# A change to a kernel

A Trainium2 kernel in raw Bass. Each change is traced through the code before it is run; then its result is given, and at the end why.

## The inputs

From the reference program:

~~~python
kernel_name = 'mk_sandwich_d1_jaxref_r4_f955a5'
~~~

The reference program's inputs, by name, type and shape:

~~~text
L0_attn_x: float32 [4, 1024, 256]
L0_attn_Wq: float32 [256, 512]
L0_attn_bq: float32 [512]
L0_attn_Wk: float32 [256, 512]
L0_attn_bk: float32 [512]
L0_attn_Wv: float32 [256, 512]
L0_attn_bv: float32 [512]
L0_attn_Wo: float32 [512, 256]
L0_attn_bo: float32 [256]
L0_attn_alpha: float32 [8, 64]
L0_attn_aug_param: float32 [1, 8, 64]
L0_attn_ln_scale: float32 [256]
L0_attn_ln_bias: float32 [256]
L0_ffn_slot_query: float32 [1, 16, 256]
L0_ffn_d_Wq: float32 [256, 256]
L0_ffn_d_Wk: float32 [256, 256]
L0_ffn_d_Wv: float32 [256, 256]
L0_ffn_d_Wo: float32 [256, 256]
L0_ffn_d_bq: float32 [256]
L0_ffn_d_bk: float32 [256]
L0_ffn_d_bv: float32 [256]
L0_ffn_d_bo: float32 [256]
L0_ffn_c_Wq: float32 [256, 256]
L0_ffn_c_Wk: float32 [256, 256]
L0_ffn_c_Wv: float32 [256, 256]
L0_ffn_c_Wo: float32 [256, 256]
L0_ffn_c_bq: float32 [256]
L0_ffn_c_bk: float32 [256]
L0_ffn_c_bv: float32 [256]
L0_ffn_c_bo: float32 [256]
L0_ffn_e_ln_g: float32 [16, 256]
L0_ffn_e_ln_b: float32 [16, 256]
L0_ffn_e_W1: float32 [16, 256, 1024]
L0_ffn_e_b1: float32 [16, 1024]
L0_ffn_e_Wg: float32 [16, 256, 1024]
L0_ffn_e_bg: float32 [16, 1024]
L0_ffn_e_W2: float32 [16, 1024, 256]
L0_ffn_e_b2: float32 [16, 256]
~~~

## The kernel

This version passes the check below. Parts that the changes do not touch are left out, as marked.

~~~python
import concourse.bass as bass
from concourse import mybir
from contextlib import ExitStack
F32 = mybir.dt.float32
F32R = mybir.dt.float32r
ALU = mybir.AluOpType
ACT = mybir.ActivationFunctionType
X = mybir.AxisListType.X
P = 128
B, S, D = 4, 1024, 256
KC = D // P
INNER, HEADS = 512, 8
CH = INNER // P
T = 512
TJ = T // P
HALVES = S // T
# ... lines 17 to 24 left out
RING = 3
# ... lines 26 to 50 left out
class Unit:
    def __init__(self, b, h):
        self.b, self.h, self.n = b, h, b * HALVES + h
    def next(self):
        return Unit(self.b, 1) if self.h == 0 else Unit(self.b + 1, 0)
    def prev(self):
        return Unit(self.b, 0) if self.h == 1 else Unit(self.b - 1, 1)
def build(nc, a, out):
    ctx = ExitStack()
    with ctx:
# ... lines 61 to 64 left out
        x1_dram = nc.dram_tensor("x1_scratch", (B, HALVES, P, TJ, D), F32).ap()
# ... lines 66 to 102 left out
        x, x_res = x_pair[:, 0], x_pair[:, 1]
# ... lines 104 to 114 left out
        xn2 = sb("xn2", [P, HALVES * TJ, D])
# ... lines 116 to 127 left out
        mv3 = sb("mv3", [P, TJ, 2])
        mv4 = sb("mv4", [P, TJ, 2])
        r1 = sb("r1", [P, 2, TJ])
        r2 = sb("r2", [P, 2, TJ])
        r3 = sb("r3", [P, 2, TJ])
        r4 = sb("r4", [P, 2, TJ])
# ... lines 134 to 142 left out
        ring = sb("ring", [P, RING, GROUP, 1024])
# ... lines 144 to 187 left out
        qh_in = late.rearrange("p (h m s) -> p h m s", h=2 * HALVES, m=HM)[:, 0:HALVES]
        x1_in = late2.rearrange("p (h j d) -> p h j d", h=2 * HALVES, d=D)[:, 0:HALVES]
# ... lines 190 to 200 left out
        x_in, xr_in = sem("x_in"), sem("xr_in")
# ... lines 202 to 204 left out
        piece_in = [sem(f"piece_in{i}") for i in range(RING)]
        qh_back = [sem("qh_back0"), sem("qh_back1")]
        x1_back = [sem("x1_back0"), sem("x1_back1")]
        consts_made, sel_split, tanh_alpha, rates_made = sem("consts_made"), sem("sel_split"), sem("tanh_alpha"), sem("rates_made")
        w_hi_made, w_lo_made, rows_hi, rows_lo, rows_zero, rows_twice = (
            sem("w_hi_made"), sem("w_lo_made"), sem("rows_hi"), sem("rows_lo"), sem("rows_zero"), sem("rows_twice"))
        fold_pe, fold_dve, m_hi_made, m_lo_made = sem("fold_pe"), sem("fold_dve"), sem("m_hi_made"), sem("m_lo_made")
        ln1_stats, ln1_rate, xn_made = sem("ln1_stats"), sem("ln1_rate"), sem("xn_made")
        t1_done, x_hi_made, x_lo_made = sem("t1_done"), sem("x_hi_made"), sem("x_lo_made")
# ... lines 214 to 219 left out
        gain_made, ln3_stats, ln3_rate, ln3_made = sem("gain_made"), sem("ln3_stats"), sem("ln3_rate"), sem("ln3_made")
        x1_made, ln4_stats, ln4_rate, xn2_made = sem("x1_made"), sem("ln4_stats"), sem("ln4_rate"), sem("xn2_made")
        t2_done, x2_hi_made, x2_lo_made = sem("t2_done"), sem("x2_hi_made"), sem("x2_lo_made")
        s_done, qp_done, s_made, qh_made = sem("s_done"), sem("qp_done"), sem("s_made"), sem("qh_made")
        smax_made, p_made, pn_made = sem("smax_made"), sem("p_made"), sem("pn_made")
        pt_done, pt_made, z_pair, zt_made = sem("pt_done"), sem("pt_made"), sem("z_pair"), sem("zt_made")
# ... lines 226 to 236 left out
        x_dram = a["L0_attn_x"].rearrange("b (h j p) d -> b h p j d", h=HALVES, j=TJ)
# ... lines 238 to 247 left out
        def _(sp):
            for _, name, n in VECTORS:
# ... lines 250 to 252 left out
                elif len(vector.shape) == 3:
                    vector = vector.rearrange("o h d -> (o h d)")
                first = at_row[name][0]
                sp.dma_start(vec_rows[first:first + n, :], vector.rearrange("(c p) -> c p", p=P)).then_inc(vec_in, 16)
# ... lines 257 to 259 left out
            sp.dma_start(x, x_dram[0, 0]).then_inc(x_in, 16)
            sp.dma_start(dwq, chunks(a["L0_ffn_d_Wq"])).then_inc(fold_in, 16)
            sp.dma_start(dwk, chunks(a["L0_ffn_d_Wk"])).then_inc(fold_in, 16)
            sp.dma_start(cwq, chunks(a["L0_ffn_c_Wq"])).then_inc(fold_in, 16)
            sp.dma_start(slot_in, a["L0_ffn_slot_query"].rearrange("o s d -> (o s) d")).then_inc(fold_in, 16)
            sp.dma_start(wo[:], chunks(a["L0_attn_Wo"])).then_inc(fold_in, 16)
            for i, name in enumerate(("L0_attn_bo", "L0_ffn_c_bo")):
                sp.dma_start(bias_rows[:, i], row(a[name], 1)).then_inc(small_in, 16)
            sp.dma_start(lns_r[:], row(a["L0_attn_ln_scale"])).then_inc(small_in, 16)
            sp.dma_start(lnb_r[:], row(a["L0_attn_ln_bias"])).then_inc(small_in, 16)
            sp.wait_ge(xn_made, 1)
            sp.dma_start(x, x_dram[0, 1]).then_inc(x_in, 16)
            def piece(g, k):
                w = a[("L0_ffn_e_W1", "L0_ffn_e_Wg", "L0_ffn_e_W2")[k // 2]]
# ... lines 274 to 285 stand in the diff
                if u.n is not None and not (isinstance(u.n, int) and u.n == HALVES * B - 1):
                    w = u.next()
                    sp.dma_start(x_res, x_dram[w.b, w.h]).then_inc(xr_in, 16)
                sp.wait_ge(qh_made, HM * (u.n + 1))
                sp.dma_start(qh_dram[u.b, :, :, u.h * T:(u.h + 1) * T], qh[:]).then_inc(qh_out, 16)
            def stage(b, first, last):
                for h in range(HALVES):
                    u = Unit(b, h)
# ... lines 294 to 306 stand in the diff
                sp.dma_start(dst, chunks(a["L0_ffn_" + name])).then_inc(late_in, 16)
            sp.dma_start(dbv_r, row(a["L0_ffn_d_bv"], 64)).then_inc(late_in, 16)
            sp.dma_start(dbo_r, row(a["L0_ffn_d_bo"], 64)).then_inc(late_in, 16)
            for b in range(B):
                rows = slice(b * NS, (b + 1) * NS)
                sp.dma_start(slot_r[rows, :], a["L0_ffn_slot_query"].rearrange("o s d -> (o s) d")).then_inc(late_in, 16)
                sp.dma_start(eg_r[rows, :], a["L0_ffn_e_ln_g"]).then_inc(late_in, 16)
                sp.dma_start(eb_r[rows, :], a["L0_ffn_e_ln_b"]).then_inc(late_in, 16)
            sp.wait_ge(wo_done, 2 * HALVES * B)
            sp.dma_start(b1t[:, 0], a["L0_ffn_e_b1"].rearrange("e (p c) -> p e c", p=P)).then_inc(late_in, 16)
            sp.dma_start(b1t[:, 1], a["L0_ffn_e_bg"].rearrange("e (p c) -> p e c", p=P)).then_inc(late_in, 16)
            def refill(g, k):
                sp.wait_ge(piece_used, PIECES * g + k + 1)
                piece(g if k < RING else g + 1, (k + RING) % PIECES)
# ... lines 321 to 323 left out
            for k in range(RING):
                refill(NS // GROUP - 1, k)
            sp.wait_ge(qh_out, 16 * HALVES * B)
            sp.wait_ge(x1_out, 16 * HALVES * B)
# ... lines 328 to 344 left out
            for h in range(HALVES):
# ... lines 346 to 357 left out
        def _(pool):
# ... lines 359 to 375 left out
            link(nc.gpsimd.affine_select(out=sel_raw, in_=sel_raw, compare_op=ALU.not_equal, fill=1.0, base=0,
                                         pattern=[[-2, CH], [-1, 2], [0, 64]], channel_multiplier=1))
            nc.gpsimd.affine_select(out=sel_raw, in_=sel_raw, compare_op=ALU.not_equal, fill=1.0, base=-32,
                                    pattern=[[-2, CH], [-1, 2], [0, 64]], channel_multiplier=1).then_inc(consts_made, 1)
            def rate(mv, r, n, ready, at, done):
                pool.wait_ge(ready, at)
                link(nc.gpsimd.tensor_tensor(r[:, 0, 0:n], mv[:, :, 1], minus_half[:, 0:n], ALU.pow))
                nc.gpsimd.tensor_tensor(r[:, 1, 0:n], mv[:, :, 0], r[:, 0, 0:n], ALU.mult).then_inc(done, 1)
            def q_state(u, c):
                pool.wait_ge(scan_made, CH * u.n + c + 1)
                nc.gpsimd.tensor_tensor(v[:, u.h, c], q[:, u.h, c], st[:, c % 2], ALU.mult).then_inc(qst_made, 1)
            def stage(b, first, last):
                for h in range(HALVES):
                    u = Unit(b, h)
# ... lines 390 to 407 stand in the diff
            pool.wait_ge(small_in, 16 * SMALL_LOADS)
            stage(0, True, False)
            with pool.Fori(1, B - 1) as b:
                own.enter(b - 1, POOL_OWN)
                stage(b, False, False)
                own.leave(B - 2)
            stage(B - 1, False, True)
            u = Unit(B - 1, 1)
            rate(mv2, r2, TJ, ln2_stats, u.n + 1, ln2_rate)
            rate(mv3, r3, TJ, ln3_stats, u.n + 1, ln3_rate)
            rate(mv4, r4, TJ, ln4_stats, u.n + 1, ln4_rate)
            pool.wait_ge(wo_done, 2 * HALVES * B)
            nc.gpsimd.memset(hcur, 0.0)
            nc.gpsimd.memset(at, 0.0).then_inc(pads_made, 1)
# ... lines 422 to 438 left out
            def f_turn(b):
                for i in range(PAIRS):
# ... lines 441 to 443 left out
                    if rated.there:
                        if rated.after(2):
                            pool.wait_ge(f_norm2, rated.n - 1)
                        rate(mv5[:, rated.i % 2], r5[:, rated.i % 2], 2, f_stats, rated.n + 1, f_rate)
# ... lines 448 to 458 left out
        def _(act):
# ... lines 460 to 462 left out
            nc.scalar.copy(sel[:], sel_raw.rearrange("r c a n -> r c (a n)")).then_inc(sel_split, 1)
# ... lines 464 to 472 left out
            def ln1(u):
                act.wait_ge(ln1_rate, u.n + 1)
                if not (isinstance(u.n, int) and u.n == 0):
                    act.wait_ge(t1_done, KC * u.n)
                for j in range(TJ):
                    ins = nc.scalar.activation(xn[:, j], x[:, j], ACT.Identity,
                                               bias=r1[:, 1, j:j + 1], scale=r1[:, 0, j:j + 1])
                ins.then_inc(xn_made, 1)
            def ln3(u):
                act.wait_ge(ln3_rate, u.n + 1)
                for j in range(TJ):
                    ins = nc.scalar.activation(o[:, j], o[:, j], ACT.Identity,
                                               bias=r3[:, 1, j:j + 1], scale=r3[:, 0, j:j + 1])
                ins.then_inc(ln3_made, 1)
# ... lines 487 to 492 left out
            def qv(u, c):
                act.wait_ge(q_done, CH * u.n + c + 1)
                if not (isinstance(u.b, int) and u.b == 0):
                    act.wait_ge(qst_made, CH * (u.n - 2) + c + 1)
                    act.wait_ge(inner_made, CH * (u.n - 2) + c + 1)
                nc.scalar.activation(q[:, u.h, c], bank[0][:], ACT.Identity, bias=bq_c[:, c:c + 1]).then_inc(q_made, 1)
                act.wait_ge(v_done, CH * u.n + c + 1)
                if not (isinstance(u.b, int) and u.b == 0):
                    act.wait_ge(wo_done, 2 * (u.n - 1))
                nc.scalar.activation(v[:, u.h, c], bank[2][:], ACT.Identity, bias=bv2[:, c:c + 1],
                                     scale=keep2[:, c:c + 1]).then_inc(v_made, 1)
            def tanh_q(u, c):
                act.wait_ge(q_made, CH * u.n + c + 1)
                if not (isinstance(u.n, int) and u.n == 0 and c < 2):
                    act.wait_ge(inner_made, CH * u.n + c - 1)
                nc.scalar.activation(th[:, c % 2], q[:, u.h, c], ACT.Tanh, scale=aug_half[:, c:c + 1]).then_inc(th_made, 1)
            def softmax_exp(u):
                act.wait_ge(cen_made, u.n + 1)
                nc.scalar.activation(att[:], att[:], ACT.Exp, scale=RECUR_SCALE).then_inc(exp_made, 1)
            def att_high(u):
                act.wait_ge(att_t_done, u.n + 1)
# ... lines 514 to 525 stand in the diff
                        act.wait_ge(pt_done, 4 * u.b)
                    nc.scalar.activation(sc[:, m, u.h * T:(u.h + 1) * T], bank[m][:], ACT.Identity,
                                         bias=m_bias[:, m:m + 1]).then_inc(s_made, 1)
                for m in range(HM):
                    act.wait_ge(qp_done, HM * u.n + m + 1)
                    if m == 0 and not (isinstance(u.n, int) and u.n == 0):
                        act.wait_ge(qh_out, 16 * u.n)
                    nc.scalar.activation(qh[:, m], bank[(2, 0)[m]][:], ACT.Identity,
                                         bias=cbq_c[:, m:m + 1]).then_inc(qh_made, 1)
            def slot_exp(b):
                act.wait_ge(smax_made, b + 1)
# ... lines 537 to 549 stand in the diff
                        .then_inc(zt_made, 1)
            def ln4(u):
                act.wait_ge(ln4_rate, u.n + 1)
                if u.h == 0 and not (isinstance(u.b, int) and u.b == 0):
                    act.wait_ge(z_pair, 4 * u.b)
                for j in range(TJ):
                    ins = nc.scalar.activation(xn2[:, u.h * TJ + j], x1[:, j], ACT.Identity,
                                               bias=r4[:, 1, j:j + 1], scale=r4[:, 0, j:j + 1])
                ins.then_inc(xn2_made, 1)
            def stage(b, first, last):
                for h in range(HALVES):
                    u = Unit(b, h)
                    ahead = not (last and h == 1)
                    p = None if first and h == 0 else u.prev()
                    with_slots = h == 1 and not first
                    softmax_exp(u)
                    if ahead:
                        qv(u.next(), 0)
                    att_high(u)
# ... lines 569 to 594 stand in the diff
            ln1(Unit(0, 1))
            for c in range(CH):
                qv(Unit(0, 0), c)
            x_high(Unit(0, 1))
            act.wait_ge(fold_pe, 3)
            nc.scalar.copy(m_hi[:], bank[6][:].rearrange("p (k n) -> p k n", k=KC)).then_inc(m_hi_made, 1)
            stage(0, True, False)
            with act.Fori(1, B - 1) as b:
                stage(b, False, False)
            stage(B - 1, False, True)
# ... lines 605 to 613 stand in the diff
                for k in range(KC):
                    ins = nc.scalar.copy(hcur[:, k, :, 0:B],
                                         ht[:, k, :, bass.ds(g * GROUP, GROUP)].rearrange("p b j -> p j b"))
                ins.then_inc(hcur_made, 1)
                act.wait_ge(piece_used, PIECES * g + 2)
                nc.scalar.copy(u_sb[:, 0:512], bank[0][:])
                nc.scalar.copy(u_sb[:, 512:1024], bank[1][:]).then_inc(u_out, 1)
                act.wait_ge(ug_made, g + 1)
                nc.scalar.activation(eug.rearrange("p w c j b -> p (w c j b)"),
                                     ug.rearrange("p w c j b -> p (w c j b)"), ACT.Exp, scale=-1.0).then_inc(eug_made, 1)
                act.wait_ge(piece_used, PIECES * g + 6)
                nc.scalar.copy(ysb, bank[0][:, 0:D]).then_inc(y_out, 1)
            act.wait_ge(vp_done, 1)
            for i in range(4):
# ... lines 628 to 662 left out
        def _(dve):
# ... lines 664 to 681 left out
            def ln1(u):
                dve.wait_ge(x_in, 16 * (u.n + 1))
                if not (isinstance(u.n, int) and u.n == 0):
                    dve.wait_ge(ln1_rate, u.n)
                moments(lambda j: x[:, j], mv1, EPS, ln1_stats)
            def x_low(u):
                for k in range(KC):
                    dve.wait_ge(x_hi_made, KC * u.n + k + 1)
                    nc.vector.tensor_tensor(x_lo[:, k], bank[3 + k][:], x_hi[:, k], ALU.subtract).then_inc(x_lo_made, 1)
            def q_times_k(u, c):
                dve.wait_ge(q_made, CH * u.n + c + 1)
                dve.wait_ge(k_done, CH * u.n + c + 1)
                if not (isinstance(u.n, int) and u.n == 0 and c < 2):
                    dve.wait_ge(sum_done, CH * u.n + c - 1)
                nc.vector.scalar_tensor_tensor(out=qk[:, c % 2], in0=bank[1][:], scalar=bk_c[:, c:c + 1],
                                               in1=q[:, u.h, c], op0=ALU.add, op1=ALU.mult).then_inc(qk_made, 1)
# ... lines 698 to 712 left out
            def recur(u, c):
                dve.wait_ge(spread_done, CH * u.n + c + 1)
                dve.wait_ge(v_made, CH * u.n + c + 1)
                nc.vector.tensor_tensor(v[:, u.h, c], bank[6 + c % 2][:], v[:, u.h, c], ALU.mult).then_inc(val_made, 1)
                dve.wait_ge(val_made, CH * u.n + c + 1)
                if not (isinstance(u.n, int) and u.n == 0 and c < 2):
                    dve.wait_ge(qst_made, CH * u.n + c - 1)
                initial = 0.0 if u.h == 0 else carry[:, c:c + 1]
                nc.vector.tensor_tensor_scan(st[:, c % 2], decay[:, c:c + 1].to_broadcast([P, T]), v[:, u.h, c],
                                             initial, ALU.mult, ALU.add).then_inc(scan_made, 1)
                if u.h == 0:
                    dve.wait_ge(scan_made, CH * u.n + c + 1)
                    link(nc.vector.tensor_copy(carry[:, c:c + 1], st[:, c % 2, T - 1:T]))
# ... lines 726 to 747 left out
            def ln3(u):
                dve.wait_ge(gain_made, u.n + 1)
                moments(lambda j: o[:, j], mv3, EPS, ln3_stats)
            def ln4(u):
                dve.wait_ge(ln3_made, u.n + 1)
                dve.wait_ge(xr_in, 16 * (u.n + 1))
                if not (isinstance(u.n, int) and u.n == 0):
                    dve.wait_ge(x1_out, 16 * u.n)
                    dve.wait_ge(xn2_made, u.n)
                nc.vector.tensor_tensor(x1[:], o[:], x_res, ALU.add).then_inc(x1_made, 1)
                dve.wait_ge(x1_made, u.n + 1)
                moments(lambda j: x1[:, j], mv4, EPS, ln4_stats)
            def x2_low(u):
                for k in range(KC):
                    dve.wait_ge(x2_hi_made, KC * u.n + k + 1)
                    nc.vector.tensor_tensor(x2_lo[:, k], bank[3 + k][:], x2_hi[:, k], ALU.subtract).then_inc(x2_lo_made, 1)
            def slot_max(b):
                dve.wait_ge(s_made, HM * HALVES * (b + 1))
                link(nc.vector.tensor_reduce(cmx[:], sc[:], X, ALU.max))
                nc.vector.tensor_scalar(cneg[:], cmx[:], -SCORE_SCALE, None, ALU.mult).then_inc(smax_made, 1)
            def slot_norm(b):
                dve.wait_ge(p_made, HM * (b + 1))
                link(nc.vector.reciprocal(crec[:], csum[:]))
                for m in range(HM):
                    nc.vector.tensor_scalar(sc[:, m], sc[:, m], crec[:, m:m + 1], None, ALU.mult).then_inc(pn_made, 1)
            def stage(b, first, last):
                for h in range(HALVES):
                    u = Unit(b, h)
                    ahead = not (last and h == 1)
                    p = None if first and h == 0 else u.prev()
                    with_slots = h == 1 and not first
                    softmax(u)
                    if p:
                        ln2(p)
                    if ahead:
                        q_times_k(u.next(), 0)
                    if p:
# ... lines 785 to 820 stand in the diff
            link(ins)
            nc.vector.memset(ones_parts[0:1, :].bitcast(F32), 1.0)
            nc.vector.memset(ones_parts[32:33, :].bitcast(F32), 1.0).then_inc(rows_zero, 1)
            dve.wait_ge(vec_turned, 1)
            nc.vector.tensor_copy(vec[:], bank[7][:, 0:VROWS]).then_inc(vec_made, 1)
            dve.wait_ge(tanh_alpha, 1)
            nc.vector.tensor_scalar(decay[:], alpha_c, 0.5, 0.5, ALU.mult, ALU.add)
            link(nc.vector.tensor_scalar(keep2[:], alpha_c, -1.0, 1.0, ALU.mult, ALU.add))
            nc.vector.tensor_tensor(bv2[:], bv_c, keep2[:], ALU.mult)
            nc.vector.tensor_scalar(aug_half[:], aug_c, 0.5, None, ALU.mult).then_inc(rates_made, 1)
            ln1(Unit(0, 0))
            for k in range(KC):
                dve.wait_ge(w_hi_made, k + 1)
                nc.vector.tensor_tensor(w_lo[:, k], w_raw[:, k], w_hi[:, k], ALU.subtract).then_inc(w_lo_made, 1)
# ... lines 835 to 837 left out
            nc.vector.tensor_tensor(bo_parts[32:33, :], bias_rows[:, 0], bo_parts[0:1, :], ALU.subtract).then_inc(rows_lo, 1)
            nc.vector.tensor_tensor(cbo_parts[32:33, :], bias_rows[:, 1], cbo_parts[0:1, :], ALU.subtract).then_inc(rows_lo, 1)
            dve.wait_ge(w_hi_made, KC + 1)
            nc.vector.tensor_tensor(cq_lo[:], cwq, cq_hi[:], ALU.subtract).then_inc(w_lo_made, 1)
            x_low(Unit(0, 0))
            ln1(Unit(0, 1))
            for c in range(CH):
                q_times_k(Unit(0, 0), c)
            x_low(Unit(0, 1))
# ... lines 847 to 858 left out
            nc.vector.tensor_tensor(m_lo[:], bank[6][:].rearrange("p (k n) -> p k n", k=KC), m_hi[:], ALU.subtract) \
                .then_inc(m_lo_made, 1)
# ... lines 861 to 866 left out
            u = Unit(B - 1, 1)
# ... lines 868 to 871 left out
            ln3(u)
            ln4(u)
            x2_low(u)
            slot_max(B - 1)
            slot_norm(B - 1)
# ... lines 877 to 972 left out
        def _(pe):
            def t1(u, prev):
                pe.wait_ge(xn_made, u.n + 1)
                for k in range(KC):
                    prev(k)
# ... lines 978 to 980 left out
            def project(dst, w_h, w_l, x_h, x_l, cols, done):
                n = 0
                for k in range(KC):
                    for w, r in ((w_h, x_h), (w_h, x_l), (w_l, x_h)):
                        ins = nc.tensor.matmul(dst, w[:, k, cols], r[:, k], start=n == 0, stop=n == 3 * KC - 1)
                        n += 1
                ins.then_inc(done, 1)
            def qkv(u, c, free):
                if c == 0:
                    pe.wait_ge(x_hi_made, KC * (u.n + 1))
                    pe.wait_ge(x_lo_made, KC * (u.n + 1))
                cols = slice(c * P, (c + 1) * P)
                for w, done in ((0, q_done), (1, k_done), (2, v_done)):
# ... lines 994 to 997 left out
                    project(bank[w][:], w_hi[:, :, w], w_lo[:, :, w], x_hi, x_lo, cols, done)
# ... lines 999 to 1012 left out
            def spread(u, c):
                if c == 0:
                    pe.wait_ge(att_lo_made, u.n + 1)
                if c >= 2:
                    pe.wait_ge(val_made, CH * u.n + c - 1)
                elif not (isinstance(u.n, int) and u.n == 0):
                    pe.wait_ge(ln2_made, u.n)
                nc.tensor.matmul(bank[6 + c % 2][:], sel[:, c], att_parts[:], start=True, stop=True) \
                    .then_inc(spread_done, 1)
            def out_project(u):
                pe.wait_ge(inner_made, CH * (u.n + 1))
                for p in range(2):
                    for j in (2 * p, 2 * p + 1):
                        for c in range(CH):
                            ins = nc.tensor.matmul(bank[6 + p][:, (j % 2) * D:(j % 2 + 1) * D],
                                                   v[:, u.h, c, j * P:(j + 1) * P], wo[:, c], start=c == 0, stop=False)
# ... lines 1029 to 1043 stand in the diff
                    ins.then_inc(t2_done, 1)
                pe.wait_ge(x2_hi_made, KC * (u.n + 1))
                pe.wait_ge(x2_lo_made, KC * (u.n + 1))
                late = isinstance(u.n, int) and u.n + 2 >= HALVES * B
                for m in range(HM):
                    if m == 0 and late:
                        pe.wait_ge(qh_made, HM * u.n)
                    elif m == 0:
                        pe.wait_ge(q_made, CH * (u.n + 3))
                    elif after_slots:
                        pe.wait_ge(zt_made, KC * u.b)
                    elif final:
                        pe.wait_ge(s_made, HM * u.n)
                    else:
                        pe.wait_ge(qk_made, CH * (u.n + 3))
                    project(bank[m][:], m_hi, m_lo, x2_hi, x2_lo, slice(m * P, (m + 1) * P), s_done)
                for m in range(HM):
                    if m == 1:
                        pe.wait_ge(s_made, HM * u.n + 1)
                    elif after_slots:
                        pe.wait_ge(zt_made, KC * u.b)
                    elif final:
                        pe.wait_ge(qh_made, HM * u.n)
                    else:
                        pe.wait_ge(v_made, CH * (u.n + 3))
                    project(bank[(2, 0)[m]][:], cq_hi, cq_lo, x2_hi, x2_lo, slice(m * P, (m + 1) * P), qp_done)
# ... lines 1070 to 1076 stand in the diff
                    for i in range(2):
                        for m in range(HM):
                            ins = nc.tensor.transpose(bank[3 + t % 2][:, i * HQ + m * P:i * HQ + (m + 1) * P],
                                                      sc[:, m, (2 * t + i) * P:(2 * t + i + 1) * P], ident[:])
                    ins.then_inc(pt_done, 1)
                def add(t):
                    pe.wait_ge(pt_made, 4 * b + t + 1)
                    if t == 0:
                        if ahead:
                            pe.wait_ge(qk_made, CH * (HALVES * b + 5))
                            pe.wait_ge(v_made, CH * (HALVES * b + 5))
                        else:
                            pe.wait_ge(s_made, HM * HALVES * (b + 1))
                            pe.wait_ge(qh_made, HM * (HALVES * b + 1) + 1)
                    for i in range(2):
                        for k in range(KC):
                            ins = nc.tensor.matmul(bank[1 + k][:, 0:HQ], xn2[:, 2 * t + i, k * P:(k + 1) * P], pt[:, t % 2, i],
                                                   start=t + i == 0, stop=t == 3 and i == 1)
                    ins.then_inc(z_pair, 1)
                turn(0)
                for t in range(4):
                    if t < 3:
                        turn(t + 1)
                    add(t)
            def stage(b, first, last):
                for h in range(HALVES):
                    u = Unit(b, h)
                    ahead = not (last and h == 1)
                    w = u.next()
                    head_sums(u, 3)
                    def banks012(i):
                        if first:
                            pe.wait_ge((q_made, qk_made, v_made)[i], CH * w.n)
                        elif i == 0:
                            pe.wait_ge(qh_made, HM * (w.n - 2))
                        elif i == 1:
                            pe.wait_ge(s_made, HM * (w.n - 2))
# ... lines 1114 to 1125 stand in the diff
                    if ahead:
                        qkv(w, 1, banks012)
                        head_sums(w, 0)
                    spread(u, 0)
                    spread(u, 1)
                    if ahead:
                        qkv(w, 2, banks012)
                        head_sums(w, 1)
                    spread(u, 2)
                    spread(u, 3)
                    if ahead:
                        qkv(w, 3, banks012)
# ... lines 1138 to 1148 stand in the diff
            t1(Unit(0, 0), lambda k: None)
            pe.wait_ge(w_lo_made, KC)
            for c in range(CH):
                qkv(Unit(0, 0), c, lambda i: None)
                if c:
                    head_sums(Unit(0, 0), c - 1)
            t1(Unit(0, 1), lambda k: pe.wait_ge(x_lo_made, k + 1))
            pe.wait_ge(fold_in, 16 * FOLD_LOADS)
            pe.wait_ge(small_in, 16 * SMALL_LOADS)
            for k in range(KC):
                nc.tensor.transpose(bank[7][:, k * NS:(k + 1) * NS], slot_in[:, k * P:(k + 1) * P], ident[0:NS, 0:NS])
            for m in range(HM):
                for k in range(KC):
                    ins = nc.tensor.transpose(bank[6][:, m * D + k * P:m * D + (k + 1) * P], dwk[:, k, m * P:(m + 1) * P], ident[:])
# ... lines 1163 to 1168 left out
            ins.then_inc(fold_pe, 1)
            pe.wait_ge(fold_dve, 2)
            for k in range(KC):
                for m in range(HM):
                    nc.tensor.matmul(bank[6][:, k * HQ + m * P:k * HQ + (m + 1) * P], wkt[:, m, k * P:(k + 1) * P], qbd[:, m],
                                     start=True, stop=True)
            for m in range(HM):
                ins = nc.tensor.matmul(bank[7][:, m:m + 1], qbd[:, m], dbk_c[:, m:m + 1], start=True, stop=True)
            ins.then_inc(fold_pe, 1)
            pe.wait_ge(m_lo_made, 1)
            pe.wait_ge(rows_lo, 2)
            pe.wait_ge(w_lo_made, KC + 1)
            pe.wait_ge(sel_split, 1)
            stage(0, True, False)
# ... lines 1183 to 1189 stand in the diff
            pe.wait_ge(qh_made, HM * HALVES * B)
            for h in range(MH):
                for k in range(KC):
                    ins = nc.tensor.matmul(bank[0][0:64, h * 16:(h + 1) * 16], zt[:, k, h].rearrange("p b q -> p (b q)"),
                                           d_wv[:, k, h * 16:(h + 1) * 16], start=k == 0, stop=k == KC - 1)
            ins.then_inc(c_pe, 1)
            pe.wait_ge(c_dve, 1)
            for k in range(KC):
                ins = nc.tensor.transpose(bank[1][:, k * 64:(k + 1) * 64], vo[:, k * P:(k + 1) * P], ident[0:64, 0:64])
            ins.then_inc(c_pe, 1)
            pe.wait_ge(c_dve, 2)
            for k in range(KC):
                ins = nc.tensor.matmul(bank[2][0:64, 0:D], vot[:, k], d_wo[:, k], start=k == 0, stop=k == KC - 1)
            ins.then_inc(c_pe, 1)
# ... lines 1204 to 1210 left out
            with pe.Fori(0, NS // GROUP) as g:
                pe.wait_ge(hcur_made, g + 1)
                for k in range(PIECES):
# ... lines 1214 to 1221 left out
                    pe.wait_ge(piece_in[k % RING], (g * 2 + (k // RING + 1)) * 16)
                    if k < 4:
                        for n in range(2):
                            for j in range(GROUP):
                                ins = nc.tensor.matmul(bank[2 * (k // 2) + n][32 * j:32 * j + 32, :], hcur[:, part(k), j],
                                                       ring[:, k % RING, j, n * 512:(n + 1) * 512],
                                                       start=k % 2 == 0, stop=k % 2 == 1, tile_position=(0, 32 * j))
                    else:
                        for c in range(4):
                            for j in range(GROUP):
                                cc = part(k) * 4 + c
                                ins = nc.tensor.matmul(bank[0][32 * j:32 * j + 32, 0:D], at[:, cc, j],
                                                       ring[:, k % RING, j, c * D:(c + 1) * D],
# ... lines 1235 to 1314 left out
~~~

## The check

Each version is built for the chip and then run in the instruction-level simulator with its race detector on. The run must end, and the outputs must be finite and agree with the reference within bounds. A version can fail by a data race, a semaphore race, a deadlock, NaN or inf, wrong values, a read of memory that it has not written, or a refusal by the build. The simulator fills memory that was never written with NaN and refuses most reads of bytes that still belong to an earlier tile.

## Change 1, to the kernel above

~~~diff
--- before.py
+++ after.py
@@ -274,12 +274,7 @@
                 src = w.rearrange("(g j) (p r) n -> g p j (r n)", j=GROUP, p=P)[g]
                 sp.dma_start(ring[:, k % RING], src[:, :, part(k) * 1024:(part(k) + 1) * 1024]) \
                     .then_inc(piece_in[k % RING], 16)
-            sp.wait_ge(w_lo_made, KC + 1)
-            sp.wait_ge(m_lo_made, 1)
-            sp.wait_ge(sel_split, 1)
-            sp.wait_ge(rows_lo, 2)
-            for k in range(RING):
-                piece(0, k)
+            sp.dma_start(x_res, x_dram[0, 0]).then_inc(xr_in, 16)
             def stored(u):
                 sp.wait_ge(x1_made, u.n + 1)
                 sp.dma_start(x1_dram[u.b, u.h], x1[:]).then_inc(x1_out, 16)
@@ -294,13 +289,21 @@
                     if not last:
                         sp.wait_ge(xn_made, u.n + 2)
                         sp.dma_start(x, x_dram[b + 1, h]).then_inc(x_in, 16)
-                    if not (first and h == 0):
+                    if first and h == 0:
+                        sp.wait_ge(w_lo_made, KC + 1)
+                        sp.wait_ge(m_lo_made, 1)
+                        sp.wait_ge(sel_split, 1)
+                        sp.wait_ge(rows_lo, 2)
+                        piece(0, 0)
+                    else:
                         stored(u.prev())
-            sp.dma_start(x_res, x_dram[0, 0]).then_inc(xr_in, 16)
+                        if first:
+                            piece(0, 1)
             stage(0, True, False)
             with sp.Fori(1, B - 1) as b:
                 stage(b, False, False)
             stage(B - 1, False, True)
+            piece(0, 2)
             stored(Unit(B - 1, 1))
             sp.wait_ge(inner_made, CH * HALVES * B)
             for dst, name in ((d_wv, "d_Wv"), (d_wo, "d_Wo"), (c_wk, "c_Wk"), (c_wv, "c_Wv"), (c_wo, "c_Wo")):
@@ -390,18 +393,17 @@
                     p = None if first and h == 0 else u.prev()
                     if p:
                         rate(mv2, r2, TJ, ln2_stats, p.n + 1, ln2_rate)
+                        rate(mv3, r3, TJ, ln3_stats, p.n + 1, ln3_rate)
+                    q_state(u, 0)
+                    q_state(u, 1)
+                    if p:
+                        rate(mv4, r4, TJ, ln4_stats, p.n + 1, ln4_rate)
+                    q_state(u, 2)
+                    q_state(u, 3)
                     if not last:
                         w = Unit(b + 1, h)
                         pool.wait_ge(xn_made, w.n)
                         rate(mv1, r1, TJ, ln1_stats, w.n + 1, ln1_rate)
-                    q_state(u, 0)
-                    q_state(u, 1)
-                    if p:
-                        rate(mv3, r3, TJ, ln3_stats, p.n + 1, ln3_rate)
-                    q_state(u, 2)
-                    q_state(u, 3)
-                    if p:
-                        rate(mv4, r4, TJ, ln4_stats, p.n + 1, ln4_rate)
             rate(mv1, r1, TJ, ln1_stats, 1, ln1_rate)
             pool.wait_ge(xn_made, 1)
             rate(mv1, r1, TJ, ln1_stats, 2, ln1_rate)
@@ -514,12 +516,13 @@
                 if not (isinstance(u.n, int) and u.n == 0):
                     act.wait_ge(spread_done, CH * u.n)
                 nc.scalar.copy(att_parts[0:HEADS, :], bank[5][0:HEADS, :]).then_inc(att_hi_made, 1)
-            def project(u):
+            def x2_high(u):
                 for k in range(KC):
                     act.wait_ge(t2_done, KC * u.n + k + 1)
                     if k == 0 and not (isinstance(u.n, int) and u.n == 0):
                         act.wait_ge(qp_done, HM * u.n)
                     nc.scalar.copy(x2_hi[:, k], bank[3 + k][:]).then_inc(x2_hi_made, 1)
+            def projected(u):
                 for m in range(HM):
                     act.wait_ge(s_done, HM * u.n + m + 1)
                     if m == 0 and u.h == 0 and not (isinstance(u.b, int) and u.b == 0):
@@ -537,13 +540,14 @@
                 for m in range(HM):
                     nc.scalar.activation(sc[:, m], sc[:, m], ACT.Exp, bias=cneg[:, m:m + 1], scale=SCORE_SCALE,
                                          accum_out=csum[:, m:m + 1]).then_inc(p_made, 1)
-            def slots(b):
-                for t in range(4):
+            def slot_weights(b, steps):
+                for t in steps:
                     act.wait_ge(pt_done, 4 * b + t + 1)
                     if t >= 2:
                         act.wait_ge(z_pair, 4 * b + t - 1)
                     nc.scalar.copy(pt[:, t % 2], bank[3 + t % 2][:].rearrange("p (t n) -> p t n", t=2)) \
                         .then_inc(pt_made, 1)
+            def slot_sums(b):
                 act.wait_ge(z_pair, 4 * b + 4)
                 for k in range(KC):
                     nc.scalar.copy(zt[:, k, :, b, :], bank[1 + k][:, 0:HQ].rearrange("p (h q) -> p h q", q=NS)) \
@@ -569,26 +573,32 @@
                     if ahead:
                         qv(u.next(), 1)
                     tanh_q(u, 0)
+                    if p:
+                        ln3(p)
                     tanh_q(u, 1)
-                    if not last:
-                        ln1(Unit(b + 1, h))
+                    if ahead:
+                        qv(u.next(), 2)
                     if with_slots:
                         slot_exp(b - 1)
                     if ahead:
-                        qv(u.next(), 2)
+                        qv(u.next(), 3)
+                    if with_slots:
+                        slot_weights(b - 1, (0, 1))
+                    if p:
+                        ln4(p)
                     tanh_q(u, 2)
+                    if with_slots:
+                        slot_weights(b - 1, (2, 3))
+                        slot_sums(b - 1)
+                    tanh_q(u, 3)
                     if p:
-                        ln3(p)
-                    if ahead:
-                        qv(u.next(), 3)
-                    tanh_q(u, 3)
-                    if with_slots:
-                        slots(b - 1)
+                        x2_high(p)
+                    if not last:
+                        ln1(Unit(b + 1, h))
+                    if p:
+                        projected(p)
                     if not last:
                         x_high(Unit(b + 1, h))
-                    if p:
-                        ln4(p)
-                        project(p)
             act.wait_ge(rates_made, 1)
             ln1(Unit(0, 0))
             x_high(Unit(0, 0))
@@ -605,9 +615,11 @@
             u = Unit(B - 1, 1)
             ln3(u)
             ln4(u)
-            project(u)
+            x2_high(u)
+            projected(u)
             slot_exp(B - 1)
-            slots(B - 1)
+            slot_weights(B - 1, range(4))
+            slot_sums(B - 1)
             act.wait_ge(pads_made, 1)
             act.wait_ge(c_dve, 5)
             with act.Fori(0, NS // GROUP) as g:
@@ -785,36 +797,35 @@
                         dve.wait_ge(ln2_stats, p.n + 1)
                         ln2_gain(p)
                     att_low(u)
-                    if not last:
-                        ln1(Unit(b + 1, h))
                     if p:
                         ln2_shift(p)
+                        ln3(p)
                     if ahead:
                         q_times_k(u.next(), 1)
                     if with_slots:
                         slot_max(b - 1)
                     recur(u, 0)
+                    recur(u, 1)
+                    if ahead:
+                        q_times_k(u.next(), 2)
+                    if with_slots:
+                        slot_norm(b - 1)
                     if p:
-                        ln3(p)
-                    recur(u, 1)
+                        ln4(p)
                     inner(u, 0)
                     if ahead:
-                        q_times_k(u.next(), 2)
+                        q_times_k(u.next(), 3)
                     recur(u, 2)
+                    recur(u, 3)
                     inner(u, 1)
-                    if with_slots:
-                        slot_norm(b - 1)
-                    recur(u, 3)
                     if p:
-                        ln4(p)
+                        x2_low(p)
+                    if not last:
+                        ln1(Unit(b + 1, h))
                     inner(u, 2)
-                    if ahead:
-                        q_times_k(u.next(), 3)
                     inner(u, 3)
                     if not last:
                         x_low(Unit(b + 1, h))
-                    if p:
-                        x2_low(p)
             nc.vector.memset(att_parts[:].bitcast(F32), 0.0)
             for t in (ones_parts, bo_parts, cbo_parts):
                 ins = nc.vector.memset(t[:].bitcast(F32), 0.0)
@@ -1029,15 +1040,15 @@
                         ins = nc.tensor.matmul(bank[6 + p][:, (j % 2) * D:(j % 2 + 1) * D], ones_parts[:], bo_parts[:],
                                                start=False, stop=True)
                     ins.then_inc(wo_done, 1)
-            def slot_scores(u, t1_ahead, after_slots, final):
+            def slot_scores(u, after_slots, final):
                 pe.wait_ge(xn2_made, u.n + 1)
                 for k in range(KC):
-                    if t1_ahead:
-                        pe.wait_ge(x_lo_made, KC * (u.n + 3) + k + 1)
-                    elif after_slots:
+                    if after_slots:
                         pe.wait_ge(pt_made, 4 * u.b - 1 + k)
+                    elif final:
+                        pe.wait_ge(x2_lo_made, KC * (u.n - 1) + k + 1)
                     else:
-                        pe.wait_ge(x2_lo_made, KC * (u.n - 1) + k + 1)
+                        pe.wait_ge(x_lo_made, KC * (u.n + 2) + k + 1)
                     for j in range(TJ):
                         ins = nc.tensor.transpose(bank[3 + k][:, j * P:(j + 1) * P],
                                                   xn2[:, u.h * TJ + j, k * P:(k + 1) * P], ident[:])
@@ -1070,7 +1081,9 @@
             def slots(b, ahead):
                 pe.wait_ge(pn_made, HM * (b + 1))
                 def turn(t):
-                    if t < 2:
+                    if t < 2 and ahead:
+                        pe.wait_ge(x_lo_made, KC * (HALVES * b + 4) + t + 1)
+                    elif t < 2:
                         pe.wait_ge(x2_lo_made, KC * (HALVES * b + 1) + t + 1)
                     else:
                         pe.wait_ge(pt_made, 4 * b + t - 1)
@@ -1114,12 +1127,10 @@
                         else:
                             pe.wait_ge(qh_made, HM * (w.n - 3) + 1)
                     def banks34(k):
-                        if first:
+                        if first and h == 0:
                             pe.wait_ge(x_lo_made, KC * (u.n + 1) + k + 1)
-                        elif h == 0:
-                            pe.wait_ge(x2_lo_made, KC * (u.n - 2) + k + 1)
                         else:
-                            pe.wait_ge(pt_made, 4 * b - 1 + k)
+                            pe.wait_ge(x2_lo_made, KC * (u.n - 1) + k + 1)
                     if ahead:
                         qkv(w, 0, banks012)
                     att_transpose(u)
@@ -1138,11 +1149,11 @@
                         head_sums(w, 2)
                     if h == 1 and not first:
                         slots(b - 1, ahead)
+                    if not (first and h == 0):
+                        slot_scores(u.prev(), h == 1 and not first, False)
                     if not last:
                         t1(Unit(b + 1, h), banks34)
                     out_project(u)
-                    if not (first and h == 0):
-                        slot_scores(u.prev(), not last, h == 1 and not first, False)
             pe.wait_ge(consts_made, 1)
             pe.wait_ge(vec_in, 16 * len(VECTORS))
             nc.tensor.transpose(bank[7][:, 0:VROWS], vec_rows, ident[0:VROWS, 0:VROWS]).then_inc(vec_turned, 1)
@@ -1183,7 +1194,7 @@
             with pe.Fori(1, B - 1) as b:
                 stage(b, False, False)
             stage(B - 1, False, True)
-            slot_scores(Unit(B - 1, 1), False, False, True)
+            slot_scores(Unit(B - 1, 1), False, True)
             slots(B - 1, False)
             pe.wait_ge(late_in, 16 * LATE_LOADS)
             pe.wait_ge(zt_made, KC * B)
~~~

### Trace

1. The hunks, in order.
- SP: the four waits and `piece(0, 0..2)` leave the preamble. The first load of `x_res` moves up to there. `piece(0, 0)` goes after those waits in the first half-stage, `piece(0, 1)` into the second, `piece(0, 2)` after the stages (`ring`, `piece_in`, `xr_in`).
- Pool: `rate(mv3…)` goes before `q_state(u, 0)`, `rate(mv4…)` after `q_state(u, 1)`, `rate(mv1…)` to the end.
- ACT: `project` splits into `x2_high` and `projected`; `slots` into `slot_weights(b, steps)` and `slot_sums(b)`. The stage is reordered: `ln4(p)` now stands between `slot_weights(b - 1, (0, 1))` and `slot_weights(b - 1, (2, 3))`; the tail calls follow the split.
- DVE: `ln1`, `ln3`, `ln4`, `x2_low`, `slot_norm`, `q_times_k`, `recur` and `inner` are reordered.
- PE: `slot_scores` loses `t1_ahead` and moves before `t1`. The waits on banks 3 and 4 change in `slot_scores`, `turn` and `banks34`.

2. SP. `piece(0, k)` only fills `ring[:, k]` and increments `piece_in[k]` by 16. The four waits still precede `piece(0, 0)` on the same queue, and pieces 1 and 2 come later. `x_res` is now loaded without those waits. `x_res` is `x_pair[:, 1]`; the line that gives `x_pair` its bytes is left out, so whether startup data shares them cannot be read here. Its reader, DVE `ln4`, still has `dve.wait_ge(xr_in, 16 * (u.n + 1))`.

3. PE banks 3 and 4, stage 0. With h = 0, `t1(Unit(1, 0))` waits `x_lo_made >= KC*1 + k + 1`, that is 3 and 4: `x_low(Unit(0, 1))`, the last reader. With h = 1, `slot_scores(Unit(0, 0))` waits `KC*2 + k + 1` = 5, 6, which is `x_low(Unit(1, 0))` at the end of the previous half. Then `t1(Unit(1, 1))` waits `x2_lo_made >= KC*0 + k + 1` = 1, 2, from `x2_low(Unit(0, 0))`. DVE issues that before `ln1` and `x_low` of the same half. Each wait names the last reader, and its increment can be reached.

4. PE banks 3 and 4, stage 1. With h = 0, `slot_scores(Unit(0, 1))` waits `KC*3 + k + 1` = 7, 8, from `x_low(Unit(1, 1))` in stage 0. With h = 1, `turn(0)` and `turn(1)` of `slots(0, True)` wait `KC*4 + t + 1` = 9, 10, from `x_low(Unit(2, 0))` at the end of h = 0. After the slots, `slot_scores(Unit(1, 0))` waits `pt_made >= 4*1 - 1 + k` = 3, 4. These counts fit, provided `pt_made` gets to 4.

5. Pool and DVE in stage 0, h = 1. `rate(mv3)` needs `ln3_stats`; DVE gives it in `ln3(p)` before `recur(u, 0)`, so `q_state(u, 0)`, which needs `scan_made`, is not held up wrongly. `rate(mv4)` needs `ln4_stats` from DVE `ln4(p)`, which follows `recur(u, 1)` and needs `ln3_made` from ACT. ACT's `ln3(p)` precedes `tanh_q(u, 1)`. DVE's `recur(u, 2)` needs `qst_made >= CH*u.n + 1`, from `q_state(u, 0)`, before `rate(mv4)`. No cycle.

6. ACT in stage 0, h = 1: p = `Unit(0, 0)`, so `p.b` is the integer 0 and `ln4` skips its `z_pair` wait. `with_slots` is False. `x2_high` follows `t2_done` from `slot_scores(Unit(0, 0))`, which needs only `xn2_made` 1 and the 5, 6 of step 3. Stage 0 closes. In stage 1, h = 0, p = `Unit(0, 1)` has `h == 1`, so `ln4` skips the wait again, and no slots run.

7. ACT in stage 1, h = 1, b = 1: p = `u.prev()` = `Unit(1, 0)`, `with_slots` True. Does `ln4(p)` fit between the two calls of `slot_weights`? Its lines are `if u.h == 0 and not (isinstance(u.b, int) and u.b == 0):` and `act.wait_ge(z_pair, 4 * u.b)`. Here `u.h` is 0 and `u.b` is the loop's `b`, of value 1, so the queue waits for `z_pair >= 4`.

8. Who brings `z_pair` to 4? PE `add(t)` ends with `ins.then_inc(z_pair, 1)`, once per t. No slots ran before stage 1, so the count starts at 0, and `slots(0, True)` takes it to 4 only when `add(3)` is done. The same scale appears in `slot_sums`: `act.wait_ge(z_pair, 4 * b + 4)` with b = 0.

9. PE in `slots(0, True)` runs turn(0), turn(1), add(0), turn(2), add(1), turn(3), add(2), add(3). `add(t)` waits `pt_made >= 4*0 + t + 1`. ACT's `slot_weights(0, (0, 1))` copies t = 0 and t = 1, so `pt_made` reaches 2; add(0) and add(1) run and `z_pair` reaches 2. `turn(2)` waits `pt_made >= 1` and `turn(3)` waits `pt_made >= 2`; both pass. `add(2)` waits `pt_made >= 3`.

10. The third increment of `pt_made` is the t = 2 copy in `slot_weights(0, (2, 3))`. ACT issues it after `ln4(p)` and `tanh_q(u, 2)`. ACT is stopped in `ln4(p)` at `z_pair >= 4` with `z_pair` at 2. PE is stopped in `add(2)` at `pt_made >= 3` with `pt_made` at 2. The Trainium skill's PSUM page describes the ScalarE queue as strict FIFO, so the later copy cannot pass the waiting one. PE's own instruction stream likewise stops at its wait.

11. Can anything else break the circle? The printed increments of `pt_made` are only those of `slot_weights`, and those of `z_pair` only those of `add`; the lines given raise neither elsewhere. In the old order `slots(b - 1)` finished on ACT before `ln4(p)`, so the wait was met. The wait itself is not spurious: slots(0) reads `xn2[:, 2 * t + i]` for all eight row blocks, and `ln4(Unit(1, 0))` overwrites the first four.

12. Remaining places, briefly. `projected` after `ln1` on ACT is free of a cycle: `x_in` for that `ln1` is loaded before `stored(p)` on SP. The tail's `slot_scores(Unit(B - 1, 1), False, True)` takes the `final` branch with `x2_lo_made >= KC*6 + k + 1`, from `x2_low` of unit 6, which the last stage issues.

13. Weighing. The hidden placement of `x_pair` is an open question that the printed lines do not settle. The circle between ACT and PE is certain on every schedule, in the first trip of the loop, at h = 1. The forecast is that the run stops there, with `z_pair` at 2 and `pt_made` at 2.

Verdict before the run: it deadlocks (chance of passing: 3 in 100).

### Result

The version deadlocked.

~~~text
DeadlockException: Deadlock detected!
simulate(): machine quiescent with 28 timeline(s) still parked — deadlock:
  core 0 I-1166: parked on SemWait { wait: SyncWait { sync_type: semaphore, id: 182, ant_name: Some("z_pair"), wait_mode: sem_ge_reg, wait_value: None, wait_reg: Some("Activation_tmp_1163") }, receive_overhead_ns: 8 }
  core 0 I-158: parked on SemWait { wait: SyncWait { sync_type: semaphore, id: 176, ant_name: Some("qh_made"), wait_mode: sem_ge_reg, wait_value: None, wait_reg: Some("SP_tmp_155") }, receive_overhead_ns: 0 }
  core 0 I-2377: parked on SemWait { wait: SyncWait { sync_type: semaphore, id: 171, ant_name: Some("x2_hi_made"), wait_mode: sem_ge_reg, wait_value: None, wait_reg: Some("DVE_tmp_2374") }, receive_overhead_ns: 7 }
  core 0 I-4192: parked on SemWait { wait: SyncWait { sync_type: semaphore, id: 181, ant_name: Some("pt_made"), wait_mode: sem_ge_reg, wait_value: None, wait_reg: Some("PE_tmp_4189") }, receive_overhead_ns: 29 }
[cut]
~~~

## Trying a fix

Steps 7 to 10 found this fault. The `z_pair` line, with `Activation_tmp_1163`, is ACT in `ln4(p)`; the `pt_made` line, with `PE_tmp_4189`, is PE in `add(2)`. The thresholds stand in registers, so 4 and 3 come from the code. `ln4(p)` belongs after `slot_weights(b - 1, (2, 3))`.

~~~diff
--- before.py
+++ after.py
@@ -585,10 +585,10 @@
                     if with_slots:
                         slot_weights(b - 1, (0, 1))
-                    if p:
-                        ln4(p)
                     tanh_q(u, 2)
                     if with_slots:
                         slot_weights(b - 1, (2, 3))
                         slot_sums(b - 1)
+                    if p:
+                        ln4(p)
                     tanh_q(u, 3)
                     if p:
~~~

`pt_made` can now reach 4 before ACT asks for `z_pair >= 4`. `add(0)` needs `q_times_k(w, 3)` on DVE, which waits for no `xn2_made` of the current `p`; PE asks for that only in `slot_scores`, after the slots. `x2_high(p)` still follows `ln4(p)`, and the overwrite of `xn2` stays guarded. The risk left is a second fault in the later trips or the tail, or in the left-out lines around `x_pair` and `ring`; the printed counts show none. Chance of passing: 87 in 100.

The patched version passed the check.

The run confirms that the stages and the tail now end with a pass in the simulator; the patched version was not run on a chip. The patch cures the fault. It gives up one placement of the change: `ln4(p)` no longer stands before `tanh_q(u, 2)`, in either half. The wait at h = 1 still asks for all four increments of `z_pair`. Directly after `slot_weights(b - 1, (2, 3))`, before `slot_sums`, was another place; no run tested that.

## Why change 1 failed

The code's own waits decide the case, with in-order issue on ACT, which the Trainium skill's PSUM page gives as strict FIFO: a count wait may not stand ahead of work on its own queue that the count depends on. Before the change, `slots(b - 1)` issued all four copies ahead of `ln4(p)`. By that rule a chip would hang too; not run.

The trace in hindsight. The forecast of the trace was right, and steps 7 to 10 decided it. Step 9 passes over the `qk_made` and `v_made` waits of `add(0)`, both 20 for b = 0; DVE parked on `x2_hi_made` lies past `q_times_k(u.next(), 3)`, and ACT had passed `qv(u.next(), 3)`, so they were met. Step 11 rightly calls the wait not spurious, but does not note that, within the slots, only `add(0)` and `add(1)` read the four blocks that `ln4` overwrites. A wait for `4 * u.b - 2` would guard those reads, and that count can be reached from the first two copies. Step 2's doubt about `x_pair` rested on left-out lines; the patched version keeps the early `x_res` load, and it passed in the simulator. That says nothing of a chip.

To carry over. When a producer loop is split and a consumer with a count wait is moved between the parts, recompute whether that count can be reached from the increments already issued, and which bytes the wait really guards.
